# A change to a kernel

A Trainium2 kernel in raw Bass. Each change is traced through the code before it is run; then its result is given, and at the end why.

## The inputs

The reference program's inputs, by name, type and shape:

~~~text
L0_attn_x: float32 [1, 2048, 128]
L0_attn_Wq: float32 [128, 128]
L0_attn_bq: float32 [128]
L0_attn_Wk: float32 [128, 128]
L0_attn_Wv: float32 [128, 128]
L0_attn_bv: float32 [128]
L0_attn_Wo: float32 [128, 128]
L0_attn_bo: float32 [128]
L0_attn_lna_w: float32 [128]
L0_attn_lnb_w: float32 [128]
L0_attn_lnc_w: float32 [8]
L0_attn_lnd_w: float32 [8]
L0_attn_lq_w: float32 [8, 8]
L0_attn_lq_b: float32 [8]
L0_attn_lk_w: float32 [8, 8]
L0_attn_lk_b: float32 [8]
L0_attn_lv_w: float32 [8, 8]
L0_attn_lv_b: float32 [8]
L0_attn_threshold: float32 []
L0_attn_temp_base: float32 []
L0_attn_factor: float32 []
L0_ffn_router_w: float32 [8, 128]
L0_ffn_w_fc: float32 [8, 128, 512]
L0_ffn_b_fc: float32 [8, 512]
L0_ffn_w_proj: float32 [8, 512, 128]
L0_ffn_b_proj: float32 [8, 128]
L0_c: float32 [1, 128]
L0_wmod: float32 [128, 768]
L1_attn_W_in: float32 [64, 128]
L1_attn_W_out: float32 [128, 64]
L1_attn_log_decay: float32 [32]
L1_attn_frequencies: float32 [32]
L1_ffn_Wr: float32 [128, 8]
L1_ffn_br: float32 [8]
L1_ffn_ln_g: float32 [128]
L1_ffn_ln_b: float32 [128]
L1_ffn_W1: float32 [8, 128, 512]
L1_ffn_b1: float32 [8, 512]
L1_ffn_W2: float32 [8, 512, 128]
L1_ffn_b2: float32 [8, 128]
L1_c: float32 [1, 128]
L1_wmod: float32 [128, 768]
~~~

## The kernel

This version passes the check below. Parts that the changes do not touch are left out, as marked.

~~~python
from contextlib import ExitStack
import numpy as np
import concourse.bass as bass
from concourse import mybir
F32 = mybir.dt.float32
BF16 = mybir.dt.bfloat16
I32 = mybir.dt.int32
U32 = mybir.dt.uint32
ALU = mybir.AluOpType
ACT = mybir.ActivationFunctionType
AX = mybir.AxisListType
P = 128
# ... lines 13 to 15 left out
HEADS, HD = 16, 8
# ... lines 17 to 25 left out
WINDOWS = [W0, _up(W0), _up(_up(W0))]
WMIN = _down(_down(W0))
NA = -(-WINDOWS[2] // P)
NATT = NA * P
NWMAX = WINDOWS[2]
NPROBS = 8
NPOW = N.bit_length()
# ... lines 33 to 45 left out
TFULL = (2 * (N - NATT) - NE * (P - 1) + P - 1) // P
TMIXED = 2 * (N - NATT) // P + NE
# ... lines 48 to 70 left out
STK = 64
# ... lines 72 to 84 left out
def build_adaln(nc, A, out, rows0, rows1, back):
    ctx = ExitStack()
    with ctx:
# ... lines 88 to 90 left out
        def sem(name):
            if name not in sems:
                sems[name] = ctx.enter_context(nc.semaphore(name))
            return sems[name]
# ... lines 95 to 109 left out
        identb = sb("identb", [P, P], BF16)
        ones = sb("ones", [P, P])
        onesb = sb("onesb", [P, P], BF16)
        before = sb("before", [P, P], BF16)
# ... lines 114 to 134 left out
        pick = sb("pick", [HD, HEADS, HD])
        blockm = sb("blockm", [P, HEADS, HD])
# ... lines 137 to 140 left out
        bd = sb("bd", [P, 3, HEADS, HD])
# ... lines 142 to 147 left out
        n2T = sb("n2T", [P, NATT])
        qp = sb("qp", [P, NA * HEADS, HD])
        gl_c = sb("gl_c", [P, NA * HEADS, HD])
        gl_s = sb("gl_s", [P, NA * HEADS, HD])
        gl_m = sb("gl_m", [P, NA * HEADS])
        stack = sb("stack", [P, NA * HEADS, STK], BF16)
        qs = sb("qs", [P, HEADS // 2, NATT], BF16)
        ks = feat[:].bitcast(BF16)[:, 0:HEADS // 2 * NATT].rearrange("p (a n) -> p a n", a=HEADS // 2)
        vpx = sb("vpx", [P, NA, HEADS, HD + 1])
        oT = wmod[:].rearrange("p l c -> p (l c)").rearrange("p (g n) -> p g n", g=HEADS // 4)
        den = sb("den", [P, NA * HEADS])
# ... lines 159 to 165 left out
        kidx = sb("kidx", [P, NATT])
# ... lines 167 to 210 left out
        qs_f = qs[:].rearrange("p a n -> p (a n)").bitcast(F32)
# ... lines 212 to 222 left out
        gate_near = stack[:].rearrange("p g s -> p (g s)").bitcast(F32)[:, 0:2 * NA * D].rearrange("p (k j c) -> p k j c", k=2, c=D)
# ... lines 224 to 232 left out
        turn = sb("turn", [P, 5, NPOW])
# ... lines 234 to 239 left out
        ps = ctx.enter_context(nc.psum_tensor("ps", [P, 8, 512], F32))
# ... lines 241 to 255 left out
        RANKS_AT = [(0, P), (1, 0)]
        TOTALS_AT = (5, 0)
        def ranks(b):
            lo, hi = BATCHES[b]
            bank, at = RANKS_AT[b]
            return ps[:, bank, at:at + (hi - lo) * NE].rearrange("p (j e) -> p j e", e=NE)
# ... lines 262 to 266 left out
        STEP_AT = [(3, 0), (0, 0), (1, 0), (2, 0), (3, 3 * D)]
        def stepped(c, lo, hi):
            bank, at = STEP_AT[c]
            at += (lo - STEPS[c][0]) * D
            return ps[:, bank, at:at + (hi - lo) * D]
        TURN1F = [(4, 0), (5, 0), (6, 0), (7, 0), (3, 0)]
        def turned1f(c):
            lo, hi = STEPS[c]
            bank, at = TURN1F[c]
            return ps[:, bank, at:at + (hi - lo) * D]
# ... lines 277 to 281 left out
        PAIRS = HEADS // 2
# ... lines 283 to 286 left out
        def score_bank(it, u):
            return 2 * (u % 3)
# ... lines 289 to 307 left out
        def _(sp):
# ... lines 309 to 341 left out
            def first_tiles():
# ... lines 343 to 345 left out
                def step(k, c):
                    sp.wait_ge(sem("xs_used"), RING * k + (c + 1))
                    load_tile(0, RING * k + (c + RING), c)
                def rounds(lo, hi, at):
                    with sp.Fori(lo, hi) as k:
                        for c in range(at, at + RING):
                            step(k, c)
# ... lines 353 to 364 left out
                for t in range(RING + at):
                    step(0, t)
                turn = TFULL // RING - 1
                rounds(1, turn, at)
# ... lines 369 to 371 left out
                rounds(turn, whole, at)
                for t in range(RING * whole + at, T0 - RING):
                    step(0, t)
# ... lines 375 to 406 left out
        def _(pool):
# ... lines 408 to 417 left out
            pool.affine_select(out=pick[:], in_=pick[:], compare_op=ALU.not_equal, fill=1.0, base=0,
                               pattern=[[0, HEADS], [-1, HD]], channel_multiplier=1).then_inc(sem("pick_set"), 1)
            pool.affine_select(out=pick4[:], in_=pick4[:], compare_op=ALU.not_equal, fill=1.0, base=0,
                               pattern=[[0, 4], [-1, OROW]], channel_multiplier=1).then_inc(sem("pick_set"), 1)
            pool.affine_select(out=blockm[:], in_=blockm[:], compare_op=ALU.is_ge, fill=0.0, base=0,
                               pattern=[[-HD, HEADS], [0, HD]], channel_multiplier=1).then_inc(sem("p_block"), 1)
# ... lines 424 to 426 left out
            pool.affine_select(out=blockm[:], in_=blockm[:], compare_op=ALU.is_ge, fill=0.0, base=HD - 1,
                               pattern=[[HD, HEADS], [0, HD]], channel_multiplier=-1).then_inc(sem("block_set"), 1)
# ... lines 429 to 432 left out
            pool.memset(stack[:].bitcast(F32), 0.0).then_inc(sem("stack_clear"), 1)
            pool.wait_ge(sem("stack_clear"), 1)
            pool.memset(stack[:, :, 1:2], -1.0).then_inc(sem("stack_clear"), 1)
# ... lines 436 to 450 left out
            pool.iota(kidx[:], pattern=[[1, NATT]], base=0, channel_multiplier=0, **exact).then_inc(sem("kidx_set"), 1)
# ... lines 452 to 474 left out
            def then(ins):
                steps[0] += 1
                ins.then_inc(sem("p_step"), 1)
                pool.wait_ge(sem("p_step"), steps[0])
# ... lines 479 to 543 left out
            for k, p0 in enumerate((0, STK)):
                pool.memset(ks[p0:p0 + 1, :, WINDOWS[1]:NATT], MASKED).then_inc(sem("ks_masked"), 1)
                pool.wait_ge(sem("ks_masked"), k + 1)
            pool.wait_ge(sem("sines"), 1)
            c_, s_, cc, ss, t_ = ph[:, 7, :], ph[:, 6, :], turn[:, 2, :], turn[:, 3, :], turn[:, 4, :]
# ... lines 549 to 552 left out
            then(pool.tensor_tensor(turn[:, 0, :], c_, t_, ALU.mult))
            then(pool.tensor_tensor(turn[:, 1, :], s_, t_, ALU.mult))
            def mask_keys(it):
                nw = WINDOWS[it]
                pool.wait_ge(sem("ks_set"), 2 * it - 1)
                for p0 in (0, STK):
                    ins = pool.tensor_scalar(ks[p0:p0 + 1, 2:HEADS // 2, WMIN:nw], kidx[p0:p0 + 1, WMIN:nw].unsqueeze(1).to_broadcast([1, HEADS // 2 - 2, nw - WMIN]),
# ... lines 560 to 564 left out
            for m in range(NPOW - 2):
                if m == NPOW - 4:
                    mask_keys(1)
                L = 1 << m
                c, sn = turn[:, 0, m:m + 1], turn[:, 1, m:m + 1]
                X, Y, tc, ts = rotx[:, 0:L], roty[:, 0:L], tmp_c[:, 0:L], tmp_s[:, 0:L]
                pool.tensor_scalar(tc, X, c, None, ALU.mult)
                then(pool.tensor_scalar(ts, Y, sn, None, ALU.mult))
                then(pool.tensor_tensor(rotx[:, L:2 * L], tc, ts, ALU.subtract))
                pool.tensor_scalar(tc, X, sn, None, ALU.mult)
# ... lines 575 to 625 left out
            root(12, 16).then_inc(sem("roots"), 1)
            scales(*STEPS[0], "summed_1", "scaled_1", 1)
            scales(*STEPS[1], "summed_1", "scaled_1", 2)
            scales(*STEPS[0], "summed_2", "scaled_2", 1)
            scales(*STEPS[2], "summed_1", "scaled_1", 3)
            scales(*LAST, "summed_1", "scaled_1", 4)
            pool.wait_ge(sem("cleared1"), 16 * clears(1))
            for c, (lo, hi) in enumerate(STEPS):
                pool.wait_ge(sem("placed"), BATCH_OF[c] + 1)
                pool.wait_ge(sem("gates_all"), BATCH_OF[c] + 1)
                pool.wait_ge(sem("rows_all"), c + 1)
                pool.wait_ge(sem("x_kept"), 5 + c)
                for j in range(lo, hi):
                    send_row("all", 1, 0, j)
            for t in range(T1):
                send_tile(1, t)
            for r in range(RING):
                pool.wait_ge(sem(f"ys_sent{r}"), 16 * (len(range(r, T0, RING)) + len(range(r, T1, RING))))
        @block.scalar
        def _(act):
            for k, name in enumerate(("lq_w", "lk_w", "lv_w")):
                load(act, ln[k * HD:(k + 1) * HD, :], A["L0_attn_" + name], "lmaps")
            act.wait_ge(sem("setup_turned"), 2)
            act.copy(cols[:], ps[:, 0, 0:NROW]).then_inc(sem("cols_set"), 1)
            act.wait_ge(sem("cols_set"), 1)
            act.activation(silu[:, 0, :], cols[:, 0:2], ACT.Exp, scale=-1.0).then_inc(sem("cols_set"), 1)
            act.wait_ge(sem("w_mapped"), 1)
            for k, r in enumerate((ROW_LNA, ROW_LNB, ROW_LNB)):
                act.activation(wT[:, k, :], ps[:, 1, k * D:(k + 1) * D], ACT.Identity, scale=cols[:, r:r + 1]).then_inc(sem("wT_set"), 1)
            act.copy(wT[:, 3, :], ps[:, 1, 3 * D:4 * D]).then_inc(sem("wT_set"), 1)
            m0 = modrow[0][:].rearrange("p a c -> p (a c)")
            act.wait_ge(sem("mod_made"), 1)
            act.copy(m0[:, 256:768], ps[:, 4, :]).then_inc(sem("mod_read"), 1)
            act.copy(modcol[0][:], ps[:, 5, 0:6]).then_inc(sem("mod_read"), 1)
            act.wait_ge(sem("n2"), 1)
            act.copy(m0[:, 0:256], ps[:, 3, 0:256]).then_inc(sem("mod_read"), 1)
            act.wait_ge(sem("queries"), 1)
            act.activation(att_d[:], qp[:].rearrange("p g o -> p (g o)"), ACT.Square).then_inc(sem("squared"), 1)
            act.wait_ge(sem("mod_made"), 2)
            mr_f = modrow[1][:].rearrange("p a c -> p (a c)")
            act.copy(mr_f[:, 0:512], ps[:, 1, :]).then_inc(sem("late_read"), 1)
            act.copy(mr_f[:, 512:768], ps[:, 2, 0:256]).then_inc(sem("late_read"), 1)
            act.copy(modcol[1][:], ps[:, 3, 0:6]).then_inc(sem("late_read"), 1)
            act.wait_ge(sem("t_recur"), 1)
            for k, t in enumerate((winT, wox, woy)):
                act.copy(t[:], ps[:, 0, k * D:(k + 1) * D]).then_inc(sem("late_read"), 1)
            act.copy(b_in[:].rearrange("p l e b -> p (l e b)"), ps[:, 0, 3 * D:3 * D + 2 * NE * NB]).then_inc(sem("late_read"), 1)
            def turned(g, bank, n):
                return psb[:, bank, 0:2 * NATT].rearrange("p (a n) -> p a n", a=2)[:, :, 0:n]
            for g in range(4):
                act.wait_ge(sem("kstackT"), g + 1)
                act.copy(ks[:, 2 * g:2 * g + 2, :], turned(g, g, NATT)).then_inc(sem("ks_act"), 1)
# ... lines 678 to 683 stand in the diff
            def softmax_exp(it):
                nj, nw, U0 = blocks(it), WINDOWS[it], units_before(it)
                def exps(lo, hi):
                    for p in range(lo, hi):
                        if 2 * p >= NPROBS:
                            act.wait_ge(sem("weighed"), 4 * it + (2 * p - NPROBS) // 4 + 1)
                        for j in range(nj):
                            u = nj * p + j
                            b = weight_bank(it, u)
                            act.wait_ge(sem("st_ready"), U0 + u + 1)
                            act.activation(pair_probs[p % (NPROBS // 2)][:, :, j, 0:nw], ps[:, b:b + 2, 0:nw], ACT.Exp
                                           ).then_inc(sem("probs_ready"), 1)
                def take(g):
                    act.wait_ge(sem("weighed"), 4 * it + g + 1)
                    act.wait_ge(sem("oT_clear"), 1)
                    act.copy(oT[:, g, 0:nw], ps[:, 6 + g % 2, 0:nw]).then_inc(sem("o_taken"), 1)
                exps(0, 1)
                stack_copy(it, 7)
                exps(1, 4)
                take(0)
                exps(4, 6)
                take(1)
                exps(6, 8)
                take(2)
                if it == 2:
                    act.wait_ge(sem("gates_far"), 1)
                    for j in range(NA, NA + 8):
                        spread_gate(0, j)
                take(3)
                if it == 2:
                    for k, j in [(0, j) for j in range(NA + 8, NT)] + [(1, j) for j in range(NA, NT)]:
                        ins = spread_gate(k, j)
                    ins.then_inc(sem("gates_spread"), 1)
            def router_near():
                act.wait_ge(sem("turned"), QUADS["near"] + 1)
                act.activation(n2T[:], ps[:, TURN_BANK["near"], 0:NATT], ACT.Identity, scale=modcol[0][:, CB:CB + 1],
                               bias=modcol[0][:, SB:SB + 1]).then_inc(sem("hT"), 1)
            def router_rows(g):
                lo, hi, _ = GROUPS[g]
                for q in range(-(-(hi - lo) // 4)):
                    n = min(4, hi - lo - 4 * q) * P
                    act.wait_ge(sem("turned"), QUADS[g] + q + 1)
                    if q >= 2:
                        act.wait_ge(sem("hT_used"), QUADS[g] + q - 1)
                    act.activation(hTr[:, q % 2, 0:n], ps[:, TURN_BANK[g] + q % 2, 0:n], ACT.Identity, scale=modcol[0][:, CB:CB + 1],
                                   bias=modcol[0][:, SB:SB + 1]).then_inc(sem("hT"), 1)
            def gap_exp(g):
                lo, hi, _ = GROUPS[g]
                act.wait_ge(sem("top_gap"), NTH[g])
                act.activation(top[:, 2, lo:hi], top[:, 2, lo:hi], ACT.Exp).then_inc(sem("gap_exp"), 1)
            for it in range(3):
                if it == 1:
                    router_rows("far")
                    act.wait_ge(sem("hT_used"), 4)
                    act.copy(lg[:, NA:NT, :], ps[:, LOGIT_AT["far"][0], 0:(NT - NA) * NE].rearrange("p (j e) -> p j e", e=NE)
                             ).then_inc(sem("lg_read"), 1)
                if it:
                    act.wait_ge(sem("stackT"), 8 * it + 1)
                    act.copy(qs[:, 0:2, 0:blocks(it) * P], turned(0, 6, blocks(it) * P)).then_inc(sem("qs_first"), 1)
                for step in (1, 2, 3):
                    stack_copy(it, step)
# ... lines 745 to 750 left out
                for step in (4, 5, 6):
                    stack_copy(it, step)
# ... lines 753 to 814 left out
            def keep(lo, hi, o):
                return act.copy(x[:, lo:hi, :], o.rearrange("p (j c) -> p j c", c=D))
            keep(NT - 1, NT, in_bank(NT - 1, NT))
            keep(0, NA, in_bank(0, NA)).then_inc(sem("x_kept"), 1)
            for tiles in BANKS[:3]:
                keep(tiles[0], tiles[0] + 4, in_bank(tiles[0], tiles[0] + 4)).then_inc(sem("x_kept"), 1)
                if tiles is BANKS[0]:
                    act.wait_ge(sem("modes_read"), 4)
                    act.copy(ps[:, 7, 0:1], decay[:, 1:2]).then_inc(sem("row_placed"), 1)
# ... lines 824 to 836 left out
            def step_sent(c):
# ... lines 838 to 842 left out
                bank, at = TURN1F[c]
                normalise(xn, range(lo, hi), lambda j: ps[:, bank, at + (j - lo) * D:at + (j - lo + 1) * D], own, "rows_all")
# ... lines 845 to 870 left out
            act.copy(ps[:, 6, 0:D], modrow[1][:, GB, :]).then_inc(sem("row_placed"), 1)
            experts(1)
        @block.tensor
        def _(pe):
# ... lines 875 to 879 left out
            pe.wait_ge(sem("pick_set"), 2)
            pe.wait_ge(sem("lT_set"), 1)
            pe.matmul(ps[:, 2, 0:3 * HD], pick[:], lT[:], start=True, stop=True)
            pe.matmul(ps[:, 2, 3 * HD:4 * HD], pick4[:].rearrange("d a r -> d (a r)"), lT[:, 0:HD], start=True, stop=True).then_inc(sem("setup_turned"), 1)
            def modulation_cols(l, bank):
                for c in range(6):
                    mm = pe.matmul(ps[:, bank, c:c + 1], wmod[:, l, c * D:(c + 1) * D], silu[:, 2, l:l + 1],
                                   start=True, stop=True)
                return mm
            pe.wait_ge(sem("ld_wmod0"), 16)
            pe.wait_ge(sem("silu_set"), 1)
            pe.matmul(ps[:, 3, 0:256], siluw[:, 0, :], wmod[:, 0, 0:256], start=True, stop=True).then_inc(sem("mod_first"), 1)
            pe.wait_ge(sem("ld_wnat"), 64)
            pe.transpose(ps[:, 1, 3 * D:4 * D], wnat[:, 3, :], ident[:])
            pe.wait_ge(sem("bd_set"), 1)
            for k in range(3):
                mm = pe.matmul(ps[:, 1, k * D:(k + 1) * D], wnat[:, k, :], bd[:, k, :, :].rearrange("p h o -> p (h o)"), start=True, stop=True)
            mm.then_inc(sem("w_mapped"), 1)
            pe.matmul(ps[:, 4, :], siluw[:, 0, :], wmod[:, 0, 256:768], start=True, stop=True)
            modulation_cols(0, 5).then_inc(sem("mod_made"), 1)
            pe.wait_ge(sem("n2"), 1)
            for j in range(NA):
                mm = pe.transpose(ps[:, 0, j * P:(j + 1) * P], ahn[:, j, :], ident[:])
            mm.then_inc(sem("t_n2"), 1)
            pe.wait_ge(sem("n2T"), 1)
            pe.wait_ge(sem("wT_set"), 4)
            pe.wait_ge(sem("mod_read"), 2)
            pe.wait_ge(sem("bias_set"), 2)
            for k, bank, bias in ((1, 4, None), (0, 7, 0), (2, 5, 1)):
                for j in range(NA):
                    o = ps[:, bank, j * D:(j + 1) * D]
                    mm = pe.matmul(o, n2T[:, j * P:(j + 1) * P], wT[:, k, :], start=True, stop=bias is None)
                    if bias is not None:
                        mm = pe.matmul(o, bias_b[:, bias, :], bd[:, k, :, :].rearrange("p h o -> p (h o)"), start=False, stop=True)
                mm.then_inc(sem("projected"), 1)
            pe.wait_ge(sem("ld_wmod1"), 16)
            pe.wait_ge(sem("mod_read"), 3)
            pe.matmul(ps[:, 1, :], siluw[:, 1, :], wmod[:, 1, 0:512], start=True, stop=True)
            modulation_cols(1, 3)
            pe.matmul(ps[:, 2, 0:256], siluw[:, 1, :], wmod[:, 1, 512:768], start=True, stop=True).then_inc(sem("mod_made"), 1)
            pe.wait_ge(sem("recur_rows"), 2)
            pe.wait_ge(sem("ld_recur"), 16 * 16)
            pe.transpose(ps[:, 0, 0:D], win_n[:], ident[:])
            pe.transpose(ps[:, 0, D:2 * D], wo_n[:, 0, :], ident[:])
            pe.transpose(ps[:, 0, 2 * D:3 * D], wo_n[:, 1, :], ident[:])
            nb = NE * NB
            pe.transpose(ps[:, 0, 3 * D:3 * D + nb], b_inr[:, 0, :], ident[0:nb, 0:nb])
            pe.transpose(ps[:, 0, 3 * D + nb:3 * D + 2 * nb], b_inr[:, 1, :], ident[0:nb, 0:nb]).then_inc(sem("t_recur"), 1)
            pe.wait_ge(sem("late_read"), 7)
            def turn_group(g, bank, nj, name):
                for a in range(2):
                    for j in range(nj):
# ... lines 932 to 938 stand in the diff
            def attend(it):
                nj, nw = -(-WINDOWS[it] // P), WINDOWS[it]
                U0, G0, C0 = units_before(it), 4 * it, 7 * it
                units = PAIRS * nj
                def turn(g):
                    turn_group(g, 6 + g % 2, nj, "stackT")
# ... lines 945 to 950 stand in the diff
                        p, j = divmod(u, nj)
# ... lines 952 to 962 stand in the diff
                    for u in range(lo, hi):
                        p, j = divmod(u, nj)
                        if u < 3:
                            pe.wait_ge(sem("max_free"), U0 + units + u - 2)
                        else:
                            pe.wait_ge(sem("probs_ready"), U0 + u - 2)
                        if p % 2 == 0 and j == 0:
                            pe.wait_ge(sem("qs_act"), C0 + 4 + p // 2)
                        score_t(2 * p, j, weight_bank(it, u))
                        score_t(2 * p + 1, j, weight_bank(it, u) + 1).then_inc(sem("st_ready"), 1)
                def weigh_one(g, q, jk):
                    h = 4 * g + q
                    return pe.matmul(ps[OROW * q:OROW * q + HD + 1, 6 + g % 2, 0:nw], vpx[:, jk, h, :], probs[h % NPROBS][:, jk, 0:nw],
                                     start=(jk == 0), stop=(jk == nj - 1))
                def weigh_four(g, jk):
                    if jk == 0:
                        if g < 2:
                            pe.wait_ge(sem("qs_act"), C0 + 6 + g)
                        else:
                            pe.wait_ge(sem("o_taken"), G0 + g - 1)
                        if it == 1 and g == 1:
                            pe.wait_ge(sem("counts_read"), 1)
                    pe.wait_ge(sem("probs_ready"), U0 + nj * (2 * g + 1) + jk + 1)
                    for q in range(4):
                        mm = weigh_one(g, q, jk)
                    if jk == nj - 1:
                        mm.then_inc(sem("weighed"), 1)
                def turn_out(g):
                    pe.wait_ge(sem("o_taken"), G0 + g + 1)
                    for j in range(nj):
                        mm = pe.matmul(ps[:, j, 4 * OW * g:4 * OW * (g + 1)], oT[:, g, j * P:(j + 1) * P],
                                       omap[:].rearrange("p h c -> p (h c)"), start=True, stop=True)
                    return mm
                pe.wait_ge(sem("q_stack"), it + 1)
                turn(0)
                if it:
                    pe.wait_ge(sem("asum"), it)
                    pe.matmul(ps[:, 3, 0:1], ones[:], asum[:], start=True, stop=True).then_inc(sem("change"), 1)
                turn(1)
                pe.wait_ge(sem("qs_first"), it + 1)
                if it == 0:
                    pe.wait_ge(sem("values"), 1)
                    pe.wait_ge(sem("ks_act"), 4)
                else:
                    pe.wait_ge(sem("ks_set"), 2 * it - 1)
                scores(0, 1)
                if it == 1:
                    pe.wait_ge(sem("lg_read"), 1)
                    pe.wait_ge(sem("ks_masked"), 2)
                scores(1, nj)
                turn(2)
                scores(nj, 2 * nj)
                pe.wait_ge(sem("qs_act"), C0 + 1)
                turn(3)
                if it:
                    pe.wait_ge(sem("ks_set"), 2 * it)
                scores(2 * nj, 4 * nj)
                turn_maxima(0, 2)
                scores(4 * nj, 6 * nj)
                turn_maxima(1, 3)
                scores(6 * nj, 8 * nj)
# ... lines 1024 to 1045 left out
            def router_far():
# ... lines 1047 to 1049 left out
                def turn(q):
                    if q >= 2:
                        pe.wait_ge(sem("hT"), q - 1)
                    for j in range(4 * q, min(4 * q + 4, hi - lo)):
                        mm = pe.transpose(ps[:, TURN_BANK["far"] + q % 2, (j % 4) * P:(j % 4 + 1) * P], xn[:, lo + j, :], ident[:])
                    mm.then_inc(sem("turned"), 1)
                turn(0)
                for q in range(steps):
                    if q + 1 < steps:
                        turn(q + 1)
# ... lines 1060 to 1095 left out
            def experts(l):
# ... lines 1097 to 1104 left out
                def up(k, c):
# ... lines 1106 to 1112 left out
                    elif not isinstance(t, int) or t >= RING:
# ... lines 1114 to 1262 left out
            def totals(lo, hi):
                bank, at = TOTALS_AT
                for j in range(lo, hi):
                    mm = pe.matmul(ps[:, bank, at:at + NE], onesb[:], chosen[:, j, :], start=(j == 0), stop=(j == NT - 1))
# ... lines 1267 to 1301 left out
        def _(v):
            steps = [0]
            def then(ins):
                steps[0] += 1
                ins.then_inc(sem("v_step"), 1)
                v.wait_ge(sem("v_step"), steps[0])
# ... lines 1308 to 1351 left out
            then(v.tensor_reduce(lmean[0:HD, :], qk, AX.X, ALU.add))
# ... lines 1353 to 1363 left out
                ins = v.tensor_scalar(siluw[:, l, :], ones[:], silu[:, 2, l:l + 1], None, ALU.mult)
            ins.then_inc(sem("silu_set"), 1)
            then(v.tensor_copy(identb[:], ident[:]))
            v.wait_ge(sem("block_set"), 3)
            v.wait_ge(sem("setup_turned"), 3)
            for k in range(3):
                v.tensor_tensor(bd[:, k, :, :], blockm[:], ps[:, 2, k * HD:(k + 1) * HD].unsqueeze(1).to_broadcast([P, HEADS, HD]), ALU.mult)
            signal(v.scalar_tensor_tensor(out=omap[:, :, HD + 1:OW], in0=ps[:, 2, 3 * HD:4 * HD].unsqueeze(1).to_broadcast([P, 4, HD]), scalar=1.0 / QK_SCALE,
                                            in1=block4[:], op0=ALU.mult, op1=ALU.mult), "bd_set", 1)
            v.wait_ge(sem("ld_small"), 16 * 5)
            then(v.tensor_reduce(lmean[:], small[:, 0:2, :], AX.X, ALU.add))
            then(v.scalar_tensor_tensor(out=small[:, 0:2, :], in0=lmean[:].unsqueeze(2).to_broadcast([P, 2, HD]), scalar=-1.0 / HD, in1=small[:, 0:2, :],
                                        op0=ALU.mult, op1=ALU.add))
            then(v.tensor_tensor(small[:, 4, :], small[:, 3, :], small[:, 4, :], ALU.mult))
            v.wait_ge(sem("mod_first"), 1)
            then(v.scalar_tensor_tensor(out=ah[:], in0=rowwise(ps[:, 3, CA * D:(CA + 1) * D], NA), scalar=1.0, in1=xn[:, 0:NA, :], op0=ALU.add, op1=ALU.mult))
            then(v.tensor_tensor(ah[:], ah[:], rowwise(ps[:, 3, SA * D:(SA + 1) * D], NA), ALU.add))
            layernorm(ah, ahn, 0, NA, "n2")
            v.wait_ge(sem("t_n2"), 1)
            signal(v.tensor_copy(n2T[:], ps[:, 0, 0:NATT]), "n2T", 1)
            def clamp_gates(l):
                for c in (CA, CB):
                    v.tensor_scalar(modrow[l][:, c, :], modrow[l][:, c, :], 1.0, None, ALU.add)
                    v.tensor_scalar(modcol[l][:, c:c + 1], modcol[l][:, c:c + 1], 1.0, None, ALU.add)
                g = modrow[l][:, GA:GB + 1:GB - GA, :]
                then(v.tensor_scalar(gsign[:], g, 0.0, 2.0, ALU.is_ge, ALU.mult))
                then(v.tensor_scalar(gsign[:], gsign[:], -1.0, None, ALU.add))
                then(v.scalar_tensor_tensor(out=g, in0=g, scalar=-1.0, in1=g, op0=ALU.mult, op1=ALU.max))
                signal(v.scalar_tensor_tensor(out=g, in0=g, scalar=0.25, in1=gsign[:], op0=ALU.max, op1=ALU.mult), "gates_clamped", l + 1)
            def gate_weights(l):
                v.wait_ge(sem(f"ld_experts{l}"), 48)
                gb = ps[:, 6, 0:D].unsqueeze(1) if l else modrow[l][:, GB, :].unsqueeze(1)
                if l:
                    v.wait_ge(sem("row_placed"), 2)
                for h in range(2):
                    s = slice(NE * NB // 2 * h, NE * NB // 2 * (h + 1))
                    v.tensor_tensor(w_out[:, s, :], w_out[:, s, :], gb.to_broadcast([P, NE * NB // 2, D]), ALU.mult).then_inc(sem("out_gated"), 1)
                v.tensor_tensor(b_out[:], b_out[:], gb.to_broadcast([P, NE, D]), ALU.mult).then_inc(sem("out_gated"), 1)
            def grouped(t, nj):
                return t[:, 0:nj * HEADS, :]
            def each(ap8, nj):
                return ap8.unsqueeze(1).to_broadcast([P, nj * HEADS, HD])
            def per(ap, nj):
                return ap[:, 0:nj * HEADS].unsqueeze(2).to_broadcast([P, nj * HEADS, HD])
            def head_norm(src, nj, s1, s2, weight=None, squares=None, meanwhile=None):
                gc, gs = grouped(gl_c, nj), grouped(gl_s, nj)
                n = nj * HEADS
                if squares is None:
                    then(v.tensor_tensor(gs, grouped(src, nj), grouped(src, nj), ALU.mult))
                else:
                    gs = grouped(squares, nj)
                then(v.tensor_reduce(rs_v[:, 0:n], gs, AX.X, ALU.add))
                then(v.tensor_scalar(rs_v[:, 0:n], rs_v[:, 0:n], s1, s2, ALU.mult, ALU.add))
# ... lines 1417 to 1422 stand in the diff
            def slot(s, nj):
                return stack[:, 0:nj * HEADS, s * SLOT:(s + 1) * SLOT]
            def split(nj, firsts, copies):
                gc, r1 = grouped(gl_c, nj), grouped(gl_s, nj)
                then(v.tensor_copy(slot(firsts[0], nj), gc))
                then(v.tensor_tensor(r1, gc, slot(firsts[0], nj), ALU.subtract))
                then(v.tensor_copy(slot(firsts[1], nj), r1))
                then(v.tensor_tensor(slot(firsts[2], nj), r1, slot(firsts[1], nj), ALU.subtract))
                for a, b in copies:
                    ins = v.tensor_copy(slot(b, nj), slot(a, nj))
                return ins
            def by_group(ap):
                return ap.rearrange("p (g o) -> p g o", o=HD)
            def from_bank(bank, bias, dst):
                return v.tensor_tensor(dst, by_group(ps[:, bank, 0:NATT]), each(small[:, bias, :], NA), ALU.add)
            def queries():
                v.wait_ge(sem("projected"), 2)
                from_bank(7, 0, qp[:]).then_inc(sem("queries"), 1)
            v.wait_ge(sem("projected"), 1)
            then(from_bank(4, 1, gl_c[:]))
            head_norm(gl_c, NA, 1.0 / HD, LN_EPS, weight=4, meanwhile=queries)
            v.wait_ge(sem("stack_clear"), 3)
            signal(split(NA, K_FIRST, K_COPIES), "k_stack", 1)
            v.wait_ge(sem("squared"), 1)
            v.wait_ge(sem("queries"), 1)
            v.wait_ge(sem("state_set"), 5)
            def lowest(lgt, m, dst, lo, hi):
                n = hi - lo
                bc = lambda t: t.unsqueeze(2).to_broadcast([P, n, NE])
                c = cand[:, lo:hi, :]
                then(v.tensor_reduce(m, lgt, AX.X, ALU.max))
                then(v.tensor_tensor(c, lgt, bc(m), ALU.is_equal))
                then(v.tensor_tensor(c, c, e_rank[:].unsqueeze(1).to_broadcast([P, n, NE]), ALU.mult))
                then(v.tensor_reduce(posf[:, lo:hi], c, AX.X, ALU.max))
                then(v.tensor_tensor(dst, c, bc(posf[:, lo:hi]), ALU.is_equal))
            def read_logits(g):
                lo, hi, experts = GROUPS[g]
                n = hi - lo
                pl = ps[:, LOGIT_AT["near"][0], 0:n * NE].rearrange("p (j e) -> p j e", e=NE)
                v.wait_ge(sem("hT_used"), QUADS[g] + -(-n // 4))
                signal(v.tensor_copy(lg[:, lo:hi, :], pl), "lg_read", NTH[g])
            def choose(g):
                lo, hi, experts = GROUPS[g]
                n = hi - lo
                s = slice(lo, hi)
                if g == "far":
                    v.wait_ge(sem("lg_read"), 1)
                    v.wait_ge(sem("tables_set"), 7 + len(GROUPS))
                lowest(lg[:, s, :], top[:, 0, s], first[0][:, s, :], lo, hi)
                then(v.scalar_tensor_tensor(out=lg2[:, s, :], in0=first[0][:, s, :], scalar=-3e38, in1=lg[:, s, :], op0=ALU.mult, op1=ALU.add))
                lowest(lg2[:, s, :], top[:, 1, s], first[1][:, s, :], lo, hi)
                signal(v.tensor_tensor(chosen[:, s, :], first[0][:, s, :], first[1][:, s, :], ALU.add), "chosen", NTH[g])
                signal(v.tensor_tensor(top[:, 2, s], top[:, 1, s], top[:, 0, s], ALU.subtract), "top_gap", NTH[g])
# ... lines 1476 to 1494 left out
            def plan_far():
# ... lines 1496 to 1499 left out
                then(v.tensor_reduce(ntile[:], cmp_t, AX.X, ALU.add))
# ... lines 1501 to 1510 left out
            def plan_near():
# ... lines 1512 to 1516 left out
                then(v.tensor_reduce(ntile[:], cmp_t, AX.X, ALU.add))
# ... lines 1518 to 1522 left out
            def place(g):
# ... lines 1524 to 1534 left out
                for k in range(experts):
                    then(v.tensor_tensor(cand[:, s, :], pose[:, s, :], first[k][:, s, :], ALU.mult))
                    then(v.tensor_reduce(posf[:, s], cand[:, s, :], AX.X, ALU.add))
# ... lines 1538 to 1541 left out
            def tile_experts(t0, t1, n):
# ... lines 1543 to 1547 left out
                then(v.tensor_reduce(eidf[:, t0:t1], c, AX.X, ALU.add))
# ... lines 1549 to 1555 left out
                signal(v.tensor_tensor(gate[:, 1, s], top[:, 2, s], gate[:, 0, s], ALU.mult), "gates_" + g, 1)
            up_, dn_, conv_ = 0, 2, 4
            def outputs(it):
                nj = -(-WINDOWS[it] // P)
                return ps[:, 0:nj, 0:HEADS * OW].rearrange("p j (h c) -> p j h c", c=OW)
            def by_head(t, nj):
                return t[:, 0:nj * HEADS].rearrange("p (j h) -> p j h", h=HEADS)
            def weights_of(it):
                nj = -(-WINDOWS[it] // P)
                v.wait_ge(sem("o_turned"), it + 1)
                d3 = by_head(den, nj)
                then(v.tensor_scalar(d3, outputs(it)[:, :, :, HD], 1e-30, None, ALU.max))
                then(v.reciprocal(d3, d3))
                then(v.tensor_tensor(d3, d3, rowm[:, 0:nj].unsqueeze(2).to_broadcast([P, nj, HEADS]), ALU.mult))
                return d3.unsqueeze(3).to_broadcast([P, nj, HEADS, HD])
            def scaled(it, r):
                nj = -(-WINDOWS[it] // P)
                return v.tensor_tensor(att[it][:, 0:nj, :].rearrange("p j (h o) -> p j h o", o=HD), outputs(it)[:, :, :, 0:HD], r, ALU.mult)
            def next_queries(it):
                nj = -(-WINDOWS[it] // P)
                r = weights_of(it)
                gs = grouped(gl_s, nj)
                then(v.tensor_tensor(gs.rearrange("p (j h) o -> p j h o", h=HEADS), outputs(it)[:, :, :, HD + 1:OW], r, ALU.mult))
                then(v.tensor_tensor(grouped(qp, nj), grouped(qp, nj), gs, ALU.add))
                return r
            def window_of(it):
                last = it - 1
                df = diff[:, last:last + 1]
                v.wait_ge(sem("change"), it)
                then(v.tensor_scalar(df, ps[:, 3, 0:1], 1.0 / (N * D), None, ALU.mult))
                up, dn = flags[:, up_ + last:up_ + last + 1], flags[:, dn_ + last:dn_ + last + 1]
                v.tensor_scalar(up, df, 0.05, None, ALU.is_gt)
                then(v.tensor_scalar(dn, df, 0.001, None, ALU.is_lt))
                nxt = cw[:, it:it + 1]
                if it == 1:
                    then(v.tensor_scalar(nxt, up, float(_up(W0) - W0), float(W0), ALU.mult, ALU.add))
                    then(v.scalar_tensor_tensor(out=nxt, in0=dn, scalar=float(_down(W0) - W0), in1=nxt, op0=ALU.mult, op1=ALU.add))
                else:
                    then(v.scalar_tensor_tensor(out=nxt, in0=tsc[:, 6:7], scalar=up, in1=cw[:, last:last + 1], op0=ALU.mult, op1=ALU.add))
                    then(v.scalar_tensor_tensor(out=nxt, in0=tsc[:, 7:8], scalar=dn, in1=nxt, op0=ALU.mult, op1=ALU.add))
            def mask_keys(it, lo, hi):
                nw = WINDOWS[it]
                for p0 in (0, STK):
                    ins = v.tensor_scalar(ks[p0:p0 + 1, lo:hi, WMIN:nw], kidx[p0:p0 + 1, WMIN:nw].unsqueeze(1).to_broadcast([1, hi - lo, nw - WMIN]),
                                          cw[p0:p0 + 1, it:it + 1], MASKED, ALU.is_ge, ALU.mult)
                ins.then_inc(sem("ks_set"), 1)
            def first_copy(it, nj):
                v.wait_ge(sem("stackT"), 8 * it + 1)
                signal(v.tensor_copy(qs[:, 0:2, 0:nj * P], psb[:, 6, 0:2 * NATT].rearrange("p (a n) -> p a n", a=2)[:, :, 0:nj * P]), "qs_first", it + 1)
            def maxima(it):
                nj, nw, U0 = blocks(it), WINDOWS[it], units_before(it)
                for u in range(PAIRS * nj):
# ... lines 1608 to 1620 stand in the diff
                signal(split(nj, Q_FIRST, Q_COPIES), "q_stack", it + 1)
                if it == 0:
                    first_copy(0, nj)
                    v.wait_ge(sem("projected"), 3)
                    v.wait_ge(sem("stack_clear"), 3)
                    from_bank(5, 2, vpx[:, :, :, 0:HD].rearrange("p j h o -> p (j h) o")).then_inc(sem("values"), 1)
                    v.wait_ge(sem("kidx_set"), 2)
                else:
                    then(scaled(it - 1, r))
                    af = att[it - 1][:].rearrange("p j c -> p (j c)")
                    if it == 2:
                        then(v.tensor_tensor(att_d[:], af, att[0][:].rearrange("p j c -> p (j c)"), ALU.subtract))
                        af = att_d[:]
                    signal(v.tensor_reduce(asum[:], af, AX.X, ALU.add, apply_absolute_value=True), "asum", it)
                    window_of(it)
                    if it == 1:
                        v.wait_ge(sem("ks_masked"), 2)
                    mask_keys(it, 0, 2)
                    then(v.tensor_scalar(rowm[:], ridx[:], cw[:, it:it + 1], None, ALU.is_lt))
                maxima(it)
                if it == 0:
                    v.wait_ge(sem("mod_read"), 3)
                    clamp_gates(0)
                    v.wait_ge(sem("ld_x_rest"), 16)
                    v.wait_ge(sem("ld_scalars"), 16 * 5)
                    v.tensor_tensor(wT[:, 3, :], wT[:, 3, :], modrow[0][:, GA, :], ALU.mult)
                    then(v.tensor_tensor(ahn[:, 0, :], bo_row[:], modrow[0][:, GA, :], ALU.mult))
                    then(v.tensor_tensor(x[:], x[:], rowwise(ahn[:, 0, :], NT), ALU.add))
                    layernorm(x, xn, NA, NT, "rows_far")
                    return next_queries(0)
                if it == 1:
                    choose("far")
                    def change(f, dst):
                        base, a, b = f(W0) - W0, f(_up(W0)) - _up(W0), f(_down(W0)) - _down(W0)
                        then(v.tensor_scalar(dst, flags[:, up_:up_ + 1], float(a - base), float(base), ALU.mult, ALU.add))
                        then(v.scalar_tensor_tensor(out=dst, in0=flags[:, dn_:dn_ + 1], scalar=float(b - base), in1=dst, op0=ALU.mult, op1=ALU.add))
                    change(_up, tsc[:, 6:7])
                    change(_down, tsc[:, 7:8])
                    read_counts("far")
                    plan_far()
                    place("far")
                    then(tile_experts(0, TFULL, NE))
                    v.wait_ge(sem("decay_exp"), 1)
                    then(v.tensor_scalar(decay[:, 1:2], decay[:, 0:1], 1.0, None, ALU.add))
                    then(v.reciprocal(decay[:, 1:2], decay[:, 1:2]))
                    v.wait_ge(sem("late_read"), 7)
                    clamp_gates(1)
                    v.tensor_tensor(wox[:], wox[:], modrow[1][:, GA, :], ALU.mult)
                    then(v.tensor_tensor(woy[:], woy[:], modrow[1][:, GA, :], ALU.mult))
                    return next_queries(1)
                then(v.scalar_tensor_tensor(out=tsc[:, 6:7], in0=diff[:, 1:2], scalar=scal[:, 1:2], in1=scal[:, 0:1], op0=ALU.mult, op1=ALU.add))
                then(v.tensor_tensor(flags[:, conv_:conv_ + 1], diff[:, 1:2], tsc[:, 6:7], ALU.is_lt))
# ... lines 1673 to 1678 left out
            def longest_rotations():
                v.wait_ge(sem("rotations"), 1)
                for m in (NPOW - 2, NPOW - 1):
                    L = 1 << m
                    n = min(L, N + 1 - L)
                    c, sn = turn[:, 0, m:m + 1], turn[:, 1, m:m + 1]
                    X, Y, tc, ts = rotx[:, 0:n], roty[:, 0:n], tmp_c[:, 0:n], tmp_s[:, 0:n]
                    then(v.tensor_scalar(tc, Y, sn, None, ALU.mult))
                    then(v.tensor_scalar(ts, Y, c, None, ALU.mult))
                    then(v.scalar_tensor_tensor(out=rotx[:, L:L + n], in0=X, scalar=c, in1=tc, op0=ALU.mult, op1=ALU.subtract))
                    then(v.scalar_tensor_tensor(out=roty[:, L:L + n], in0=X, scalar=sn, in1=ts, op0=ALU.mult, op1=ALU.add))
            def attention_out():
# ... lines 1691 to 1693 left out
                signal(v.tensor_copy(n2T[:], ps[:, 5, 0:NATT]), "attT_copied", 1)
                v.wait_ge(sem("att_made"), 2)
                then(v.tensor_tensor(x[:, 0:NA, :], x[:, 0:NA, :], ps[:, 7, 0:NATT].rearrange("p (j c) -> p j c", c=D), ALU.add))
# ... lines 1697 to 1833 left out
            def choose_one(b):
# ... lines 1835 to 1840 left out
                then(v.tensor_reduce(m, pl, AX.X, ALU.max))
                signal(v.tensor_tensor(l, pl, bc(m), ALU.subtract), "lg_shifted", b + 1)
                then(v.scalar_tensor_tensor(out=c, in0=l, scalar=0.0, in1=e_rank[:].unsqueeze(1).to_broadcast([P, n, NE]), op0=ALU.is_equal, op1=ALU.mult))
                then(v.tensor_reduce(posf[:, lo:hi], c, AX.X, ALU.max))
                signal(v.tensor_tensor(chosen[:, lo:hi, :], c, bc(posf[:, lo:hi]), ALU.is_equal), "chosen", 3 + b)
            def place_one(b):
# ... lines 1847 to 1849 left out
                then(v.tensor_reduce(posf[:, lo:hi], cand[:, lo:hi, :], AX.X, ALU.add))
                signal(v.tensor_copy(posu[:, 0, lo:hi], posf[:, lo:hi]), "placed", b + 1)
            def gate_one(b):
                lo, hi = BATCHES[b]
                v.wait_ge(sem("lg_exp"), b + 1)
                then(v.tensor_reduce(posf[:, lo:hi], lg[:, lo:hi, :], AX.X, ALU.add))
                signal(v.reciprocal(token_rows[:, lo:hi, GATE], posf[:, lo:hi]), "gates_all", b + 1)
            def plan_tiles():
                bank, at = TOTALS_AT
                v.wait_ge(sem("ranked"), 3)
                c = cmp_f[:].rearrange("p (e j) -> p e j", e=NE)
                then(v.tensor_tensor(c, ps[:, bank, at:at + NE].unsqueeze(2).to_broadcast([P, NE, NT]),
                                     step128[:].unsqueeze(1).to_broadcast([P, NE, NT]), ALU.is_gt))
                then(v.tensor_reduce(ntile[:], c, AX.X, ALU.add))
# ... lines 1864 to 1868 left out
                then(v.tensor_reduce(srcf[:, 0:T1], c, AX.X, ALU.add))
# ... lines 1870 to 1919 left out
~~~

## The check

Each version is built for the chip and then run in the instruction-level simulator with its race detector on. The run must end, and the outputs must be finite and agree with the reference within bounds. A version can fail by a data race, a semaphore race, a deadlock, NaN or inf, wrong values, a read of memory that it has not written, or a refusal by the build. The simulator fills memory that was never written with NaN and refuses most reads of bytes that still belong to an earlier tile.

## Change 1, to the kernel above

~~~diff
--- before.py
+++ after.py
@@ -678,6 +678,9 @@
             def stack_copy(it, step):
                 g, n = step % 4, -(-WINDOWS[it] // P) * P
                 act.wait_ge(sem("stackT"), 8 * it + step + 1)
+                if step > 3 and n > 2 * P:
+                    act.copy(qs[:, 2 * g:2 * g + 2, 2 * P:2 * P + STK], ps[:, 6 + g % 2, NATT:NATT + 2 * STK].rearrange("p (a n) -> p a n", a=2))
+                    n = 2 * P
                 act.copy(qs[:, 2 * g:2 * g + 2, 0:n], turned(g, 6 + g % 2, n)).then_inc(sem("qs_act"), 1)
             def spread_gate(k, j):
                 return act.activation(gate_matrix(k, j), ident[:], ACT.Copy, scale=gate[:, k, j:j + 1])
@@ -932,7 +935,8 @@
                         at = j * HEADS + 4 * g + 2 * a
                         mm = pe.transpose(psb[:, bank, a * NATT + j * P:a * NATT + (j + 1) * P],
                                           stack[:, at:at + 2, :].rearrange("p h s -> p (h s)"), identb[:])
-                mm.then_inc(sem(name), 1)
+                if name:
+                    mm.then_inc(sem(name), 1)
             pe.wait_ge(sem("k_stack"), 1)
             for g in range(4):
                 turn_group(g, g, NA, "kstackT")
@@ -945,6 +949,9 @@
                 def half(t, h):
                     return t[STK * (h % 2):STK * (h % 2) + STK, h // 2, :]
                 def score(h, j, bank):
+                    if j == 2:
+                        lo = STK * (h % 2)
+                        return pe.matmul(ps[lo:lo + STK, bank, 0:nw], half(qs, h)[:, 2 * P:2 * P + STK], half(ks, h)[:, 0:nw], start=True, stop=True)
                     return pe.matmul(ps[:, bank, 0:nw], half(qs, h)[:, j * P:(j + 1) * P], half(ks, h)[:, 0:nw], start=True, stop=True)
                 def scores(lo, hi):
                     for u in range(lo, hi):
@@ -952,11 +959,20 @@
                         if U0 + u > 2:
                             pe.wait_ge(sem("max_free"), U0 + u - 2)
                         score(2 * p, j, score_bank(it, u))
-                        score(2 * p + 1, j, score_bank(it, u) + 1).then_inc(sem("s_ready"), 1)
+                        score(2 * p + 1, j, score_bank(it, u) + (j < 2)).then_inc(sem("s_ready"), 1)
                 def turn_maxima(g, copied):
                     pe.wait_ge(sem("qs_act"), C0 + copied)
                     pe.wait_ge(sem("max_free"), U0 + 2 * nj * (g + 1))
-                    turn(g)
+                    if nj < 3:
+                        turn(g)
+                        return
+                    turn_group(g, 6 + g % 2, 2, None)
+                    for a in range(2):
+                        at, o = 2 * HEADS + 4 * g + 2 * a, NATT + a * STK
+                        pe.matmul(ps[0:STK, 6 + g % 2, o:o + STK], stack[0:STK, at, :], identb[0:STK, 0:STK], start=True, stop=True)
+                        pe.matmul(ps[STK:P, 6 + g % 2, o:o + STK], stack[0:STK, at + 1, :], identb[0:STK, 0:STK], start=True, stop=False)
+                        mm = pe.matmul(ps[STK:P, 6 + g % 2, o:o + STK], stack[STK:P, at, :], identb[STK:P, STK:P], start=False, stop=True)
+                    mm.then_inc(sem("stackT"), 1)
                 def score_t(h, j, bank):
                     return pe.matmul(ps[:, bank, 0:nw], half(ks, h)[:, j * P:(j + 1) * P], half(qs, h)[:, 0:nw], start=True, stop=True)
                 def scores_t(lo, hi):
@@ -1417,6 +1433,8 @@
                 rsqrt(rs_v[:, 0:n], gl_m[:, 0:n], n)
                 if meanwhile is not None:
                     meanwhile()
+                elif nj == 3:
+                    then(v.memset(gl_m[STK:P, 2 * HEADS:3 * HEADS], 0.0))
                 then(v.tensor_tensor(gc, grouped(src, nj), per(gl_m, nj), ALU.mult))
                 if weight is not None:
                     then(v.tensor_tensor(gc, gc, each(small[:, weight, :], nj), ALU.mult))
@@ -1608,13 +1626,19 @@
                     p, j = divmod(u, nj)
                     b, at = score_bank(it, u), j * HEADS + 2 * p
                     v.wait_ge(sem("s_ready"), U0 + u + 1)
-                    v.tensor_reduce(stack[:, at:at + 2, 1], ps[:, b:b + 2, 0:nw], AX.X, ALU.max).then_inc(sem("max_free"), 1)
+                    if j == 2:
+                        out, scores = stack[:, at, 1:2], ps[:, b, 0:nw]
+                    else:
+                        out, scores = stack[:, at:at + 2, 1], ps[:, b:b + 2, 0:nw]
+                    v.tensor_reduce(out, scores, AX.X, ALU.max).then_inc(sem("max_free"), 1)
             def attend(it, r=None):
                 nj = -(-WINDOWS[it] // P)
                 head_norm(qp, nj, tsc[:, it:it + 1], tsc[:, 3 + it:4 + it], squares=by_group(att_d[:]) if it == 0 else None)
                 if it == 0:
                     v.wait_ge(sem("kstackT"), 4)
-                    v.memset(stack[:, :, 0:1], 1.0)
+                    v.memset(stack[:, 0:2 * HEADS, 0:1], 1.0)
+                    v.memset(stack[0:STK, 2 * HEADS:3 * HEADS, 0:1], 1.0)
+                    v.memset(stack[STK:P, 2 * HEADS:3 * HEADS, 0:1], 0.0)
                 if it:
                     v.wait_ge(sem("stackT"), 8 * it)
                 v.memset(stack[:, :, 1:2], 0.0)
~~~

### Trace

1. The hunks in order.
   - ACT `stack_copy`: for steps 4 to 7 with three blocks, an extra fp32 PSUM read of `ps[:, 6+g%2, 384:512]` into `qs` columns 256:320. The old copy is cut to 256 columns.
   - PE `turn_group`: the increment becomes optional.
   - PE `score`: for `j == 2`, 64-row outputs at partitions `lo:lo+64`.
   - PE `scores`: the odd head uses the same bank when `j == 2`.
   - PE `turn_maxima`: for three blocks, two transposed blocks plus six small matmuls into fp32 columns 384:512 of bank 6 or 7.
   - DVE `head_norm`: `gl_m[64:128, 32:48]` set to 0.
   - DVE `maxima`: for `j == 2`, one bank is reduced to `stack[:, at, 1:2]`.
   - DVE `attend`: column 0 of block 2 becomes 1.0 on partitions 0:64 and 0.0 on 64:128.

2. Sizes. `stack` is `[P, NA * HEADS, STK]`, and the offset `2 * HEADS` with `nj == 3` needs NA = 3 and NATT = 384. `BANKS[:3]`, `keep(0, NA)` and the last tile fit NA = 3. The definition of `_up` is left out, so whether `WINDOWS[2]` stays at or below 320 is not printed. That bound is the premise of the 64-row tail, and no printed line contradicts it.

3. Bank layout of the new turn. `psb` holds bf16, 1024 per bank. The transposes write bf16 columns 0:256 for a=0 and 384:640 for a=1. The latter ends at byte 1280. The fp32 area starts at `NATT` = 384, byte 1536. With a=0 it takes 384:448 and with a=1 448:512, ending at byte 2048, exactly the bank. There is no overlap and no second bank. The ACT read `ps[..., NATT:NATT + 2 * STK]` with `a=2` gives n = 64, matching `qs[:, 2g:2g+2, 256:320]`.

4. `score` for u = 2 (p=0, j=2). The even head uses qs and ks partitions 0:64, M = 64, output partitions 0:64. The odd head uses operands at 64:128 and output 64:128. These are column tiles 0 and 64. Both write bank b, but in different quadrants, and a `start=True` clears only its own quadrants. Could the second score erase the first's data? No: the clear covers quadrants 2 and 3, and only bits. The Trainium skill's PSUM page makes zero regions bank × quadrant.

5. Maximum. After `s_ready` reaches U0+3, DVE reads `ps[:, b, 0:nw]`, all 128 partitions freshly written. Partitions 0:64 give the even head's maxima and 64:128 the odd head's, all in `stack[:, at, 1:2]`. `max_free` still rises once per unit, so PE's `U0 + u - 2` and `U0 + 2 * nj * (g + 1)` counts are unchanged. For g=0 and nj=3 the latter is 6 units, p = 0 and 1, which are heads 0 to 3.

6. Does the small turn rebuild the heads? For g=0, a=0, `at` = 32.
   - Matmul 1 gives the transpose of `stack[0:64, 32, :]` on partitions 0:64, the even head with its maximum in row 1.
   - Matmul 2 gives `stack[0:64, 33, :]` on 64:128. Its column 1 is 0 from `v.memset(stack[:, :, 1:2], 0.0)`.
   - Matmul 3 adds `stack[64:128, 32, :]` through `identb[64:128, 64:128]`. This must be zero except in column 1.
   Slot columns: `gl_m` is 0 there, so `gc`, the first split and every remainder are 0. Column 0 is 0.0 by the new memset, while partitions 0:64 keep 1.0. The filler columns come from `pool.memset(stack..., 0.0)`. The last group, g=3, a=1, has `at` = 46 and reads 46 and 47, inside 48.

7. Is the column-0 memset overtaken? It runs only at it 0, after `kstackT` >= 4, so the K transposes have read `stack`. No printed line writes column 0 again before the attention loop is done. The keys' normalisation passes `meanwhile=queries`, so the `elif` does not zero key rows. All three query passes have `meanwhile` None and take the memset whenever nj is 3.

8. The `gl_m` memset follows `rsqrt`, whose result the next instruction already had to read safely. Its own wait is `then(...)`, before the multiply. For a two-block pass nothing changes. `qp` on rows 320 to 383 is ordinary data, so 0 times it is finite.

9. The first, unmaximised turn still transposes three full blocks, so `qs` columns 320:384 become 0 and 256:320 hold the queries. The later ACT copies replace 0:256 and 256:320. `score_t` reads `0:nw`, all written under the 320 premise.

10. ACT signals only its second copy. Both are engine instructions on the strict FIFO queue, and `qs_act` still rises once per step, keeping `C0 = 7 * it`. PE's next turn or `weigh_four` into bank 6 or 7 waits on `qs_act`, which covers both reads. `stackT` rises once per `turn_maxima`, at the last `mm`: eight per iteration. TensorE matmuls complete in program order, so that increment covers the transposes.

11. PSUM bits. Matmul 2 has `start=True` and matmul 3, directly behind it on the same bytes, `start=False`, so it accumulates. The a=1 starts clear bits only after the a=0 sums are closed.

12. One open danger: matmul 2 uses rows 0:64 and matmul 3 rows 64:128, both into partitions 64:128 of one bank. The Trainium skill's PSUM page says that different row tiles may not write one bank × quadrant at the same time and that hardware raises a collision. No wait stands between them. As a chip hazard it is real. Both are on one engine's queue with in-order completion, and whether the simulator's detector separates row tiles within TensorE is not shown.

13. Weighing: values, counts, spaces and cross-engine waits all close. The riskiest access is the accumulating pair of step 12. The line that closes its arithmetic is `start=False, stop=True` issued directly after on the same queue. If that pair is reported, it would be as a bank conflict. A window above 320 would give wrong values. The likelier forecast is a pass, with clear doubt.

Verdict before the run: it passes the check (chance of passing: 62 in 100).

### Result

The version failed with a data race.

~~~text
PsumBankConflict: PSUM bank conflict (core 0): PE WRITE(ps) and the earlier PE WRITE(ps) both use PSUM bank 6, partitions 64-95, and nothing orders them: the earlier instruction is PE instruction #288 and engine PE is only synchronized with PE instructions through #276. PSUM collision: two Tensor Engine matmuls from different row tiles (stationary operands at SBUF partitions 0 and 64, tiling mode 64x64) write the same PSUM bank quadrant (partitions 64-127 and 64-127) without ordering. The PE array runs different row tiles of one tiling mode concurrently; on trn2 this is NRT error 1004 (PSUM_COLLISION) at 4 or more fp32 columns per matmul and silently wrong sums at 1-2 columns.
Prior Instruction I-2697 :  PE Matmult out=[dt.float32@ps_set+265600:[[4096, 64], [1, 64]]] in=[dt.bfloat16@identb_set:[[128, 64], [1, 64]], dt.bfloat16@stack_set+2112:[[3072, 64], [1, 64]]] start_tensor_calc=True stop_tensor_calc=False tile_size=(64, 64) tile_position=(0, 64) 
Current Instruction I-2698 :  PE Matmult out=[dt.float32@ps_set+265600:[[4096, 64], [1, 64]]] in=[dt.bfloat16@identb_set+8256:[[128, 64], [1, 64]], dt.bfloat16@stack_set+198656:[[3072, 64], [1, 64]]] start_tensor_calc=False stop_tensor_calc=True tile_size=(64, 64) tile_position=(64, 64) 
~~~

## Trying a fix

Step 12 named this pair: I-2697 is its matmul 2, at `tile_position=(0, 64)`, and I-2698 its matmul 3, at `(64, 64)`, both on bank 6, partitions 64-127. The next `a` meets it again. Contracting over all 128 rows puts every matmul in one row tile.

~~~diff
--- before.py
+++ after.py
@@ -970,7 +970,7 @@
                     for a in range(2):
                         at, o = 2 * HEADS + 4 * g + 2 * a, NATT + a * STK
-                        pe.matmul(ps[0:STK, 6 + g % 2, o:o + STK], stack[0:STK, at, :], identb[0:STK, 0:STK], start=True, stop=True)
-                        pe.matmul(ps[STK:P, 6 + g % 2, o:o + STK], stack[0:STK, at + 1, :], identb[0:STK, 0:STK], start=True, stop=False)
-                        mm = pe.matmul(ps[STK:P, 6 + g % 2, o:o + STK], stack[STK:P, at, :], identb[STK:P, STK:P], start=False, stop=True)
+                        pe.matmul(ps[0:STK, 6 + g % 2, o:o + STK], stack[:, at, :], identb[:, 0:STK], start=True, stop=True)
+                        pe.matmul(ps[STK:P, 6 + g % 2, o:o + STK], stack[:, at + 1, :], identb[:, 0:STK], start=True, stop=False)
+                        mm = pe.matmul(ps[STK:P, 6 + g % 2, o:o + STK], stack[:, at, :], identb[:, STK:P], start=False, stop=True)
                     mm.then_inc(sem("stackT"), 1)
                 def score_t(h, j, bank):
~~~

`identb[:, 0:STK]` selects rows 0:64 and `identb[:, STK:P]` rows 64:128, so the sums are unchanged while no second row tile remains. The added rows meet zeros and are finite, and `q_stack` and `max_free` already cover their writes. Counts and spaces stay as they were. The remaining doubts are a fault hidden behind this one in the split reads or zeroed rows, and the unprinted bound of 320 on the window. A pass is likelier than not. Chance of passing: 82 in 100.

The patched version passed the check.

The run bears out the cause and the cure: the repeated pair for the second `a` is mended by the same lines, and every added product is with a zero of `identb`. It gives up only the 64-row contraction; the 64-row tail, the counts and the semaphores stay. The hunks outside `turn_maxima` passed together, and none was tested alone. The patched version was not run on a chip.

## Why change 1 failed

The rule that decides stands in the check's message and in the Trainium skill's PSUM page: TensorE writes from different row tiles of one tiling mode into one bank × quadrant need ordering, and queue order does not give it. Before the change the turn transposed all 128 rows, and the two half-row scores of a unit went to separate banks. A chip would be harmed: the page gives the collision error as measured, and these matmuls are wide enough to raise it.

The trace in hindsight. Step 12 found the pair and the rule, then left it open: "whether the simulator's detector separates row tiles within TensorE is not shown". Step 13 turned this into a pass by taking "`start=False, stop=True` issued directly after on the same queue" as the closing line, although that line gives arithmetic and no ordering. The check's own text counts a race as a failure, the slices `[0:STK]` and `[STK:P]` print the two row tiles, and the page calls the collision measured.

Step 10's "TensorE matmuls complete in program order" supports the final increment, but it does not keep two row tiles from writing at once. Step 11 treated adjacency as enough for accumulation, and the same exception spoils it.

Step 4 looked at different row tiles too, but its outputs lie on partitions 0:64 and 64:128, different quadrants, so it closes correctly; the patched version keeps that form. The doubt about a window above 320 did not come true in the simulator: the patched version keeps the 64-row tail.

To carry over. When two matmuls write the same PSUM bank and quadrant, as the pieces of one split contraction do, check whether their operands lie in different row tiles of one tiling mode; if they do, a shared queue and `start=False` do not order them.
